# A change to a kernel

A Trainium2 kernel in Tile for eight cores. Each change is traced through the code before it is run; then its result is given, and at the end why.

## The inputs

From the reference program:

~~~python
kernel_name = 'mk_seq_postln_d1_jaxref_r8_9aef4d'
~~~

The reference program's inputs, by name, type and shape, before any split over the cores:

~~~text
L0_attn_x: bfloat16 [2, 2048, 128]
L0_attn_Wq: bfloat16 [128, 512]
L0_attn_Wk: bfloat16 [128, 512]
L0_attn_Wv: bfloat16 [128, 128]
L0_attn_Wb: bfloat16 [128, 4]
L0_attn_Wg: bfloat16 [128, 128]
L0_attn_Wo: bfloat16 [128, 128]
L0_attn_norm_w: bfloat16 [32]
L0_ffn_gate_w: bfloat16 [8, 128]
L0_ffn_w1: bfloat16 [8, 128, 448]
L0_ffn_w2: bfloat16 [8, 448, 128]
L0_ffn_w3: bfloat16 [8, 128, 448]
~~~

## The kernel

This version passes the check below.

~~~python
import numpy as np
import ml_dtypes
import concourse.bass as bass
from concourse import mybir
BF = mybir.dt.bfloat16
F32 = mybir.dt.float32
U32 = mybir.dt.uint32
U16 = mybir.dt.uint16
I32 = mybir.dt.int32
ACT = mybir.ActivationFunctionType
ALU = mybir.AluOpType
AX = mybir.AxisListType
NOSYNC = mybir.DependencyInfo(mybir.DependencyClass.NoSync, mybir.DependencyReason.DATA)
HEADS = ("core_b", "hbm")
N_EXP, F_DIM, CAP = 8, 448, 640.0
LEVELS = (2, 4, 8, 16, 32, 64)
def input_shard_spec():
    return {
        "L0_attn_Wq": (None, HEADS),
        "L0_attn_Wk": (None, HEADS),
        "L0_attn_Wv": (None, HEADS),
        "L0_attn_Wb": (None, HEADS),
        "L0_attn_Wg": (None, HEADS),
    }
def _bf(a):
    return np.ascontiguousarray(a, dtype=np.float32).astype(ml_dtypes.bfloat16)
def _tables():
    i = np.arange(128)
    row, col = i[:, None], i[None, :]
    up_incl = (row <= col).astype(np.float32)
    low1 = ((row == col + 1) & (col % 2 == 0))[:, 0::2]
    up1 = ((row == col - 1) & (col % 2 == 1))[:, 1::2]
    parts = {"up_incl": up_incl, "low1": low1, "up1": up1}
    for n in LEVELS:
        off = (row // n == col // n - 1) & ((col // n) % 2 == 1)
        parts["lv%d" % n] = off.reshape(128, 64 // n, 2, n)[:, :, 1, :].reshape(128, 64)
    parts["t16"] = (row // 16 == col // 16) & (row <= col)
    parts["ones16"] = row // 16 == np.arange(8)[None, :]
    offs, at = {}, 0
    for nm, p in parts.items():
        offs[nm] = (at, at + p.shape[1])
        at += p.shape[1]
    tab = np.concatenate([np.asarray(p, np.float32) for p in parts.values()], axis=1)
    k = np.arange(64)
    kr, kc, mc = k[:, None] // 8, k[:, None] % 8, col // 16
    less = np.stack([(kc < mc) | ((kc == mc) & (kr < r)) for r in range(8)])
    return tab, offs, less
def kernel(tc, ins, outs):
    nc = tc.nc
    x, out = ins["L0_attn_x"], outs[0]
    grp = [list(range(8))]
    pid = nc.sync.partition_id()
    bidx = nc.s_assert_within(pid >> 2, 0, 1)
    tab, coff, less = _tables()
    cdram = nc.inline_tensor(_bf(tab), name="consts_tbl")
    ldram = nc.inline_tensor(_bf(less), name="less_tbl")
    with (
        tc.sbuf_pool(name="per", bufs=1) as per,
        tc.sbuf_pool(name="wrk", bufs=2) as wrk,
        tc.sbuf_pool(name="ffn", bufs=3) as ffn,
    ):
        from contextlib import ExitStack
        pa = ExitStack()
        pF = pa.enter_context(tc.psum_pool(name="pF", bufs=3))
        pP1 = pa.enter_context(tc.psum_pool(name="pP1", bufs=1))
        pQ = pa.enter_context(tc.psum_pool(name="pQ", bufs=2))
        pS = pa.enter_context(tc.psum_pool(name="pS", bufs=1))
        warm = per.tile([128, 2], F32, name="warm")
        nc.vector.memset(warm[:], 0.0)
        nc.scalar.activation(warm[:, 0:1], warm[:, 1:2], ACT.Silu)
        wsrc = per.tile([128, 512], BF, name="wsrc")
        nc.vector.memset(wsrc[:], 0.0)
        wps = pQ.tile([128, 512], F32, name="wps", tag="Q")
        for i in range(9):
            nc.tensor.matmul(wps[:], lhsT=wsrc[:, 0:128], rhs=wsrc[:], start=True, stop=True)
        ident = per.tile([128, 128], BF, name="ident")
        nc.gpsimd.memset(ident[:], 0.0)
        nc.gpsimd.affine_select(ident[:], ident[:], pattern=[[-1, 128]], base=0, channel_multiplier=1, compare_op=ALU.not_equal, fill=1.0)
        xn = per.tile([128, 16, 128], BF, name="xn")
        wqk = per.tile([128, 2, 128], BF, name="wqk")
        wvgb = per.tile([128, 65], BF, name="wvgb")
        con = per.tile([128, tab.shape[1]], BF, name="con")
        nw16 = per.tile([128, 32], BF, name="nw16")
        nc.scalar.dma_start(out=wqk[:, 0, :], in_=ins["L0_attn_Wk"][:, :])
        nc.scalar.dma_start(out=con[:], in_=cdram[:, :])
        nc.gpsimd.dma_start(out=wvgb[:, 0:32], in_=ins["L0_attn_Wv"][:, :])
        nc.gpsimd.dma_start(out=wvgb[:, 32:64], in_=ins["L0_attn_Wg"][:, :])
        nc.gpsimd.dma_start(out=wvgb[:, 64:65], in_=ins["L0_attn_Wb"][:, :])
        nc.gpsimd.dma_start(out=nw16[:], in_=ins["L0_attn_norm_w"][:].unsqueeze(0).to_broadcast([128, 32]))
        for g in range(4):
            nc.sync.dma_start(
                out=xn[:, g * 4:(g + 1) * 4, :],
                in_=x[bass.ds(bidx, 1), g * 512:(g + 1) * 512, :].rearrange("o (c p) f -> p (o c) f", p=128),
            )
            if g == 0:
                nc.sync.dma_start(out=wqk[:, 1, :], in_=ins["L0_attn_Wq"][:, :])
        wo = per.tile([128, 128], BF, name="wo")
        nc.sync.dma_start(out=wo[:], in_=ins["L0_attn_Wo"][:, :])
        gw = per.tile([8, 128], BF, name="gw")
        nc.sync.dma_start(out=gw[:], in_=ins["L0_ffn_gate_w"][:, :])
        xr = per.tile([128, 2, 2, 128], BF, name="xr")
        for h in range(2):
            for b in range(2):
                nc.sync.dma_start(
                    out=xr[:, h, b, :],
                    in_=x[b].rearrange("(h c r t) f -> h r c t f", h=2, c=8, r=8)[h, bass.ds(pid, 1)].rearrange("o c t f -> (o c) t f"),
                )
        sless = per.tile([64, 128], BF, name="sless")
        nc.sync.dma_start(out=sless[:], in_=ldram[bass.ds(pid, 1)].rearrange("o k m -> (o k) m"))
        w1 = per.tile([128, 8, F_DIM], BF, name="w1")
        w3 = per.tile([128, 8, F_DIM], BF, name="w3")
        w2 = per.tile([128, 4, 8, 128], BF, name="w2")
        nc.gpsimd.memset(w2[64:128, :, 3, :], 0.0)
        nc.gpsimd.memset(w2[0:64, :, 4, :], 0.0)
        w2d = ins["L0_ffn_w2"]
        for p in range(4):
            nc.sync.dma_start(out=w1[:, 2 * p:2 * p + 2, :], in_=ins["L0_ffn_w1"][2 * p:2 * p + 2].rearrange("e m f -> m e f"))
            nc.sync.dma_start(out=w3[:, 2 * p:2 * p + 2, :], in_=ins["L0_ffn_w3"][2 * p:2 * p + 2].rearrange("e m f -> m e f"))
            nc.sync.dma_start(out=w2[:, p, 0:3, :], in_=w2d[2 * p, 0:384].rearrange("(j q) m -> q j m", q=128))
            nc.sync.dma_start(out=w2[0:64, p, 3, :], in_=w2d[2 * p, 384:448])
            nc.sync.dma_start(out=w2[64:128, p, 4, :], in_=w2d[2 * p + 1, 0:64])
            nc.sync.dma_start(out=w2[:, p, 5:8, :], in_=w2d[2 * p + 1, 64:448].rearrange("(j q) m -> q j m", q=128))
        w1f = w1[:].rearrange("m e f -> m (e f)")
        w3f = w3[:].rearrange("m e f -> m (e f)")
        def cst(nm):
            a, b = coff[nm]
            return con[:, a:b]
        TU, lvb = [], []
        for g in range(4):
            TU.append(per.tile([128, 2, 512], BF, name="TU%d" % g))
        for s in range(2):
            lvb.append(per.tile([128, 6, 512], BF, name="lvb%d" % s))
        def preset(ap, n, eng):
            eng.tensor_copy(ap.rearrange("p l (c f) -> p (l c) f", f=128), ident[:].unsqueeze(1).to_broadcast([128, n, 128]))
        preset(TU[0][:], 8, nc.vector)
        preset(TU[1][:], 8, nc.vector)
        preset(lvb[0][:], 24, nc.vector)
        preset(lvb[1][:], 24, nc.vector)
        nhalf = per.tile([128, 4], F32, name="nhalf")
        nc.gpsimd.memset(nhalf[:], -0.5)
        ones1 = per.tile([128, 1], BF, name="ones1")
        nc.gpsimd.memset(ones1[:], 1.0)
        nwb = per.tile([128, 32], F32, name="nwb")
        nc.gpsimd.tensor_copy(nwb[:], nw16[:])
        S_ps = pS.tile([128, 32], F32, name="S_ps")
        uO = pS.tile([128, 3, 4, 32], F32, name="uO")
        st = {"S": None, "prev": None}
        G = [dict() for _ in range(4)]
        def front(g):
            d = G[g]
            tp = pF.tile([128, 512], BF, name="tp", tag="F")
            for c in range(4):
                nc.tensor.transpose(tp[:, c * 128:(c + 1) * 128], xn[:, g * 4 + c, :], ident[:])
            xT = wrk.tile([128, 512], BF, name="xT")
            nc.vector.tensor_copy(xT[:], tp[:])
            pkT = pF.tile([128, 512], F32, name="pkT", tag="F")
            nc.tensor.matmul(pkT[:], lhsT=wqk[:, 0, :], rhs=xT[:], start=True, stop=True)
            pv = pF.tile([128, 280], F32, name="pv", tag="F")
            pv4 = pv[:, 0:260].rearrange("p (c f) -> p c f", c=4)
            for c in range(4):
                nc.tensor.matmul(pv4[:, c, :], lhsT=xT[:, c * 128:(c + 1) * 128], rhs=wvgb[:], start=True, stop=True)
            sq = wrk.tile([128, 512], BF, name="sq")
            nc.scalar.activation(sq[:], pkT[:], ACT.Square)
            kT = wrk.tile([128, 512], BF, name="kT")
            nc.scalar.copy(kT[:], pkT[:])
            for c in range(4):
                nc.tensor.matmul(pv[:, 264 + c:265 + c], lhsT=sq[:, c * 128:(c + 1) * 128], rhs=ones1[:], start=True, stop=True)
            bt = wrk.tile([128, 4], F32, name="bt")
            nc.scalar.activation(bt[:], pv4[:, :, 64], ACT.Tanh, scale=0.5)
            w = wrk.tile([128, 4], F32, name="w")
            nc.vector.tensor_scalar(w[:], pv[:, 264:268], 1e-12, None, ALU.add)
            nc.vector.tensor_scalar(bt[:], bt[:], 0.5, 0.5, ALU.mult, ALU.add)
            rec = wrk.tile([128, 4], F32, name="rec")
            nc.vector.reciprocal(rec[:], w[:])
            nd = wrk.tile([128, 4], F32, name="nd")
            nc.vector.scalar_tensor_tensor(nd[:], bt[:], -1.0, rec[:], ALU.mult, ALU.mult)
            pG = pF.tile([128, 4, 128], F32, name="pG", tag="F")
            for c in range(4):
                sl = slice(c * 128, (c + 1) * 128)
                nc.tensor.matmul(pG[:, c, :], lhsT=kT[:, sl], rhs=kT[:, sl], start=True, stop=True)
            Mi = wrk.tile([128, 512], BF, name="Mi", bufs=3)
            nc.vector.tensor_tensor(Mi[:].rearrange("p (c f) -> p c f", c=4), pG[:], nd[:].unsqueeze(2).to_broadcast([128, 4, 128]), ALU.mult)
            d["T"], d["U"] = TU[g][:, 0, :], TU[g][:, 1, :]
            l1 = pF.tile([128, 2, 4, 64], F32, name="l1", tag="F")
            for c in range(4):
                Mc = Mi[:, c * 128:(c + 1) * 128]
                nc.tensor.matmul(l1[:, 1, c, :], lhsT=Mc, rhs=ident[:].rearrange("p (k w) -> p k w", w=2)[:, :, 1], start=True, stop=True)
            for c in range(4):
                Mc = Mi[:, c * 128:(c + 1) * 128]
                nc.tensor.matmul(l1[:, 0, c, :], lhsT=ident[:], rhs=Mc.rearrange("p (k w) -> p k w", w=2)[:, :, 0], start=True, stop=True)
            nc.vector.copy_predicated(
                d["U"].rearrange("p (c k w) -> p c k w", c=4, w=2)[:, :, :, 1],
                cst("up1").bitcast(U16).unsqueeze(1).to_broadcast([128, 4, 64]), l1[:, 1])
            nc.vector.copy_predicated(
                d["T"].rearrange("p (c k w) -> p c k w", c=4, w=2)[:, :, :, 0],
                cst("low1").bitcast(U16).unsqueeze(1).to_broadcast([128, 4, 64]), l1[:, 0])
            d.update(kT=kT, Mi=Mi, xT=xT, pv4=pv4, bt=bt, w=w, nd=nd)
        def front2(g):
            d = G[g]
            kT, xT, pv4, bt, w, nd = (d[k] for k in ("kT", "xT", "pv4", "bt", "w", "nd"))
            y = wrk.tile([128, 4], F32, name="y")
            nc.gpsimd.tensor_tensor(y[:], w[:], nhalf[:], ALU.pow)
            nc.gpsimd.tensor_tensor(y[:], y[:], bt[:], ALU.mult)
            vt = per.tile([128, 4, 32], BF, name="vt%d" % g)
            nc.vector.tensor_tensor(vt[:], pv4[:, :, 0:32], y[:].unsqueeze(2).to_broadcast([128, 4, 32]), ALU.mult)
            sg = wrk.tile([128, 4, 32], F32, name="sg")
            nc.scalar.activation(sg[:], pv4[:, :, 32:64], ACT.Silu)
            pq = pF.tile([128, 512], F32, name="pq", tag="F")
            nc.tensor.matmul(pq[:], lhsT=wqk[:, 1, :], rhs=xT[:], start=True, stop=True)
            qT = per.tile([128, 512], BF, name="qT%d" % g)
            nc.scalar.activation(qT[:], pq[:], ACT.Copy, scale=float(128 ** -0.5))
            pk = pF.tile([128, 4, 128], F32, name="pk", tag="F")
            for c in range(4):
                nc.tensor.matmul(pk[:, c, :], lhsT=xT[:, c * 128:(c + 1) * 128], rhs=wqk[:, 0, :], start=True, stop=True)
            kt = per.tile([128, 4, 128], BF, name="kt%d" % g)
            nc.scalar.copy(kt[:], pk[:])
            kd = per.tile([128, 4, 128], BF, name="kd%d" % g)
            nc.gpsimd.tensor_tensor(kd[:], kt[:], nd[:].unsqueeze(2).to_broadcast([128, 4, 128]), ALU.mult)
            pP = pF.tile([128, 4, 128], F32, name="pP", tag="F")
            for c in range(4):
                sl = slice(c * 128, (c + 1) * 128)
                nc.tensor.matmul(pP[:, c, :], lhsT=kT[:, sl], rhs=qT[:, sl], start=True, stop=True)
            PT = per.tile([128, 4, 128], BF, name="PT%d" % g)
            nc.vector.tensor_tensor(PT[:], pP[:], cst("up_incl").unsqueeze(1).to_broadcast([128, 4, 128]), ALU.mult)
            px = pF.tile([128, 2, 2, 128], F32, name="px", tag="F")
            for q in range(2):
                ca, cb = slice(q * 256, q * 256 + 128), slice(q * 256 + 128, q * 256 + 256)
                nc.tensor.matmul(px[:, 0, q, :], lhsT=kT[:, cb], rhs=kT[:, ca], start=True, stop=True)
                nc.tensor.matmul(px[:, 1, q, :], lhsT=kT[:, ca], rhs=qT[:, cb], start=True, stop=True)
            Mx = per.tile([128, 2, 128], BF, name="Mx%d" % g)
            nc.vector.tensor_tensor(Mx[:], px[:, 0], nd[:].rearrange("p (q w) -> p q w", w=2)[:, :, 1:2].to_broadcast([128, 2, 128]), ALU.mult)
            Px = per.tile([128, 2, 128], BF, name="Px%d" % g)
            nc.scalar.copy(Px[:], px[:, 1])
            gwt = per.tile([128, 4, 32], F32, name="gwt%d" % g)
            nc.gpsimd.tensor_tensor(gwt[:], sg[:], nwb[:].unsqueeze(1).to_broadcast([128, 4, 32]), ALU.mult)
            d.update(kt=kt, kd=kd, vt=vt, qT=qT, PT=PT, gwt=gwt, Mx=Mx, Px=Px)
        def lv_views(g, li):
            d = G[g]
            n = LEVELS[li]
            def ck(ap, w):
                return ap.rearrange("p (c k w n) -> p c k w n", c=4, w=2, n=n)[:, :, :, w, :]
            def fl(ap, w):
                return ap.rearrange("p (k w n) -> p k w n", w=2, n=n)[:, :, w, :]
            return n, d["T"], d["U"], d["Mi"], lvb[g % 2][:, li, :], ck, fl
        def lv_a(g, li):
            n, T, U, Mi, P1, ck, fl = lv_views(g, li)
            p1 = pP1.tile([128, 4, 64], F32, name="p1", tag="P")
            for c in range(4):
                nc.tensor.matmul(p1[:, c, :].rearrange("p (k n) -> p k n", n=n), lhsT=Mi[:, c * 128:(c + 1) * 128], rhs=ck(U, 1)[:, c], start=True, stop=True)
            nc.vector.copy_predicated(
                ck(P1, 1),
                cst("lv%d" % n).bitcast(U16).rearrange("p (k n) -> p k n", n=n).unsqueeze(1).to_broadcast([128, 4, 64 // n, n]),
                p1[:].rearrange("p c (k n) -> p c k n", n=n))
        def lv_b(g, li):
            n, T, U, Mi, P1, ck, fl = lv_views(g, li)
            last = n == 64
            ptu = pQ.tile([128, 2, 256], F32, name="ptu", tag="Q")
            for c in range(4):
                nc.tensor.matmul(ptu[:, 1, c * 64:(c + 1) * 64].rearrange("p (k n) -> p k n", n=n), lhsT=T[:, c * 128:(c + 1) * 128], rhs=ck(P1, 1)[:, c], start=True, stop=True)
            for c in range(0, 4, 2 if last else 1):
                nc.tensor.matmul(ptu[:, 0, c * 64:(c + 1) * 64].rearrange("p (k n) -> p k n", n=n), lhsT=P1[:, c * 128:(c + 1) * 128], rhs=ck(T, 0)[:, c], start=True, stop=True)
            nc.scalar.copy(fl(U, 1), ptu[:, 1, :].rearrange("p (k n) -> p k n", n=n))
            if not last:
                nc.scalar.copy(fl(T, 0), ptu[:, 0, :].rearrange("p (k n) -> p k n", n=n))
            else:
                nc.scalar.copy(T.rearrange("p (c h) -> p c h", h=64)[:, 0::4], ptu[:, 0, :].rearrange("p (c h) -> p c h", h=64)[:, 0::2])
        def invert2(ga, gb):
            lv_a(ga, 0)
            lv_a(gb, 0)
            for li in range(6):
                lv_b(ga, li)
                if li < 5:
                    lv_a(ga, li + 1)
                lv_b(gb, li)
                if li < 5:
                    lv_a(gb, li + 1)
        def wmat(g):
            d = G[g]
            T, U, kd = d["T"], d["U"], d["kd"]
            ux = pQ.tile([128, 2, 2, 128], F32, name="ux", tag="Q")
            for q in range(2):
                nc.tensor.matmul(ux[:, 0, q, :], lhsT=d["Mx"][:, q, :], rhs=U[:, q * 256 + 128:q * 256 + 256], start=True, stop=True)
            p2 = wrk.tile([128, 2, 128], BF, name="p2")
            nc.scalar.copy(p2[:], ux[:, 0])
            for q in range(2):
                nc.tensor.matmul(ux[:, 1, q, :], lhsT=T[:, q * 256:q * 256 + 128], rhs=p2[:, q, :], start=True, stop=True)
            Ux = per.tile([128, 2, 128], BF, name="Ux%d" % g)
            nc.vector.tensor_copy(Ux[:], ux[:, 1])
            pW = pQ.tile([128, 4, 128], F32, name="pW", tag="Q")
            for c in range(4):
                nc.tensor.matmul(pW[:, c, :], lhsT=kd[:, c, :], rhs=U[:, c * 128:(c + 1) * 128], start=True, stop=c % 2 == 0)
                if c % 2:
                    nc.tensor.matmul(pW[:, c, :], lhsT=kd[:, c - 1, :], rhs=Ux[:, c // 2, :], start=False, stop=True)
            nW = per.tile([128, 4, 128], BF, name="nW%d" % g)
            nc.scalar.copy(nW[:], pW[:])
            d.update(nW=nW, Ux=Ux)
        def chain(g):
            d = G[g]
            kt, vt, qT, PT, Px, nW, U, Ux = (d[k] for k in ("kt", "vt", "qT", "PT", "Px", "nW", "U", "Ux"))
            o = 1 + g % 2
            def mm(dst, lhsT, rhs, start=False):
                return nc.tensor.matmul(dst, lhsT=lhsT, rhs=rhs, start=start, stop=True, skip_group_check=True)
            for c in range(4):
                m = mm(uO[:, 0, c, :], U[:, c * 128:(c + 1) * 128], vt[:, c, :], c == 0)
                if c == 0 and st["prev"] is not None:
                    tc.add_manual_dep(m.ins, st["prev"].ins.name, NOSYNC, reason="bank bits")
                if c % 2:
                    mm(uO[:, 0, c, :], Ux[:, c // 2, :], vt[:, c - 1, :])
            for q in range(2):
                a, b = 2 * q, 2 * q + 1
                first, last = g == 0 and q == 0, g == 3 and q == 1
                if not first:
                    for c in (a, b):
                        mm(uO[:, 0, c, :], nW[:, c, :], st["S"][:])
                u = wrk.tile([128, 2, 32], BF, name="u")
                nc.vector.tensor_copy(u[:], uO[:, 0, a:b + 1, :])
                if not last:
                    for c in (a, b):
                        mm(S_ps[:], kt[:, c, :], u[:, c - a, :], first and c == a)
                if not first:
                    for c in (a, b):
                        mm(uO[:, o, c, :], qT[:, c * 128:(c + 1) * 128], st["S"][:])
                mm(uO[:, o, a, :], PT[:, a, :], u[:, 0, :])
                mm(uO[:, o, b, :], Px[:, q, :], u[:, 0, :])
                st["prev"] = mm(uO[:, o, b, :], PT[:, b, :], u[:, 1, :])
                if not last:
                    S = wrk.tile([128, 32], BF, name="S_sb")
                    nc.vector.tensor_copy(S[:], S_ps[:])
                    st["S"] = S
        og = [per.tile([128, 8, 32], BF, name="og%d" % h) for h in range(2)]
        def headnorm(g):
            d = G[g]
            o = 1 + g % 2
            osq = wrk.tile([128, 4, 32], F32, name="osq")
            nc.scalar.activation(osq[:], uO[:, o], ACT.Square)
            oss = wrk.tile([128, 4], F32, name="oss")
            nc.vector.tensor_reduce(oss[:], osq[:], AX.X, ALU.add)
            ors = wrk.tile([128, 4], F32, name="ors")
            nc.vector.tensor_scalar(oss[:], oss[:], 1.0 / 32, 1e-5, ALU.mult, ALU.add)
            nc.gpsimd.tensor_tensor(ors[:], oss[:], nhalf[:], ALU.pow)
            t = wrk.tile([128, 4, 32], F32, name="ogt")
            nc.vector.tensor_tensor(t[:], uO[:, o], d["gwt"][:], ALU.mult)
            nc.vector.tensor_tensor(og[g // 2][:, (g % 2) * 4:(g % 2) * 4 + 4, :], t[:], ors[:].unsqueeze(2).to_broadcast([128, 4, 32]), ALU.mult)
        rec = []
        def a2a(h):
            rg = per.tile([128, 8, 32], BF, name="rg%d" % h)
            with tc.collective(replica_groups=grp, shared_outs=[rg[:]], sems=1) as cc:
                (s,) = cc.sems
                inc = cc.remote_dma_broadcast_einops(rg[:], og[h][:], remote_sem=s, rearrange="R (S t) c d -> S (c t) R d")
                cc.wait_inc(s, inc, acquire=[rg[:]])
            rec.append(rg)
        front(0)
        front(1)
        front2(0)
        invert2(0, 1)
        front2(1)
        preset(TU[2][:], 8, nc.gpsimd)
        preset(TU[3][:], 8, nc.gpsimd)
        front(2)
        front(3)
        wmat(0)
        chain(0)
        wmat(1)
        chain(1)
        headnorm(0)
        headnorm(1)
        a2a(0)
        front2(2)
        front2(3)
        invert2(2, 3)
        wmat(2)
        chain(2)
        headnorm(2)
        wmat(3)
        chain(3)
        headnorm(3)
        a2a(1)
        gT = per.tile([128, 8], BF, name="gT")
        tpg = pF.tile([128, 8], BF, name="tpg", tag="F")
        nc.tensor.transpose(tpg[:], gw[:], ident[0:8, 0:8])
        nc.vector.tensor_copy(gT[:], tpg[:])
        iot = per.tile([128, 8], F32, name="iot")
        nc.gpsimd.iota(iot[:], [[1, 8]], base=0, channel_multiplier=0, allow_small_or_imprecise_dtypes=True)
        ones64 = per.tile([64, 128], BF, name="ones64")
        nc.gpsimd.memset(ones64[:], 1.0)
        allts = []
        def ln_stats(src, nm):
            sts = wrk.tile([128, 2, 6], F32, name="lst")
            mv = wrk.tile([128, 2, 2], F32, name="lmv")
            rs = wrk.tile([128, 2], F32, name="lrs")
            for b in range(2):
                nc.vector.bn_stats(sts[:, b, :], src[:, b, :])
            for b in range(2):
                nc.vector.bn_aggr(mv[:, b, :], sts[:, b, :])
            ve = wrk.tile([128, 2], F32, name="lve")
            nc.vector.tensor_scalar(ve[:], mv[:, :, 1], 1e-5, None, ALU.add)
            nc.gpsimd.tensor_tensor(rs[:], ve[:], nhalf[:, 0:2], ALU.pow)
            return mv, rs
        def pre(h, pool, tag):
            rg = rec[h]
            tpo = pool.tile([128, 256], BF, name="tpo", tag=tag)
            for b in range(2):
                nc.tensor.transpose(tpo[:, b * 128:(b + 1) * 128], rg[:, b * 4:(b + 1) * 4, :].rearrange("p r d -> p (r d)"), ident[:])
            oT = wrk.tile([128, 256], BF, name="oT")
            nc.vector.tensor_copy(oT[:], tpo[:])
            pY = pool.tile([128, 2, 128], F32, name="pY", tag=tag)
            for b in range(2):
                nc.tensor.matmul(pY[:, b, :], lhsT=oT[:, b * 128:(b + 1) * 128], rhs=wo[:], start=True, stop=True)
            z = wrk.tile([128, 2, 128], F32, name="z")
            nc.vector.tensor_tensor(z[:], pY[:], xr[:, h], ALU.add)
            mv, rs = ln_stats(z, "a")
            x1b = per.tile([128, 2, 128], BF, name="x1b%d" % h)
            x1 = per.tile([128, 2, 128], F32, name="x1_%d" % h)
            for b in range(2):
                nc.vector.tensor_scalar(x1b[:, b, :], z[:, b, :], mv[:, b, 0:1], rs[:, b:b + 1], ALU.subtract, ALU.mult)
            tpx = pool.tile([128, 256], BF, name="tpx", tag=tag)
            for b in range(2):
                nc.tensor.transpose(tpx[:, b * 128:(b + 1) * 128], x1b[:, b, :], ident[:])
            x1T = per.tile([128, 256], BF, name="x1T%d" % h)
            nc.vector.tensor_copy(x1T[:], tpx[:])
            return (x1, x1b), x1T
        def router(h, x1T, pool, tag):
            pl = pool.tile([128, 2, 8], F32, name="pl", tag=tag)
            for b in range(2):
                nc.tensor.matmul(pl[:, b, :], lhsT=x1T[:, b * 128:(b + 1) * 128], rhs=gT[:], start=True, stop=True)
            lg = wrk.tile([128, 2, 8], F32, name="lg")
            nc.vector.tensor_copy(lg[:], pl[:])
            top = wrk.tile([128, 2, 8], F32, name="top")
            tix = wrk.tile([128, 2, 8], U32, name="tix")
            for b in range(2):
                nc.vector.max(top[:, b, :], lg[:, b, :])
                nc.vector.max_index(tix[:, b, :], top[:, b, :], lg[:, b, :])
            tif = wrk.tile([128, 2, 8], F32, name="tif")
            nc.vector.tensor_copy(tif[:], tix[:])
            mk = wrk.tile([128, 2, 8], F32, name="mk")
            mk2 = wrk.tile([128, 2, 8], F32, name="mk2")
            iob = iot[:].unsqueeze(1).to_broadcast([128, 2, 8])
            nc.vector.tensor_tensor(mk[:], iob, tif[:, :, 0:1].to_broadcast([128, 2, 8]), ALU.is_equal)
            nc.vector.tensor_tensor(mk2[:], iob, tif[:, :, 1:2].to_broadcast([128, 2, 8]), ALU.is_equal)
            mkb = wrk.tile([128, 16], BF, name="mkb")
            nc.vector.tensor_tensor(mkb[:], mk[:].rearrange("p b e -> p (b e)"), mk2[:].rearrange("p b e -> p (b e)"), ALU.add)
            ptt = pool.tile([8, 16], F32, name="ptt", tag=tag)
            nc.tensor.matmul(ptt[:], lhsT=cst("ones16"), rhs=mkb[:], start=True, stop=True)
            tot = wrk.tile([8, 16], BF, name="tot")
            nc.vector.tensor_copy(tot[:], ptt[:])
            allt = per.tile([64, 16], BF, name="allt%d" % h)
            with tc.collective(replica_groups=grp, shared_outs=[allt[:]], sems=1) as cc:
                (s,) = cc.sems
                inc = cc.remote_dma_broadcast_einops(allt[:], tot[:], remote_sem=s, repeat="R p f -> S (R p) f")
                cc.wait_inc(s, inc, acquire=[allt[:]])
            allts.append(allt)
            nc.vector.tensor_tensor(lg[:], lg[:], top[:, :, 0:1].to_broadcast([128, 2, 8]), ALU.subtract)
            ex = wrk.tile([128, 2, 8], F32, name="ex")
            th = wrk.tile([128, 2, 8], F32, name="th")
            nc.scalar.activation(th[:], lg[:], ACT.Tanh, scale=0.5)
            nc.vector.tensor_scalar(ex[:], th[:], -1.0, 1.0, ALU.mult, ALU.add)
            nc.vector.reciprocal(ex[:], ex[:])
            nc.vector.scalar_tensor_tensor(ex[:], th[:], 1.0, ex[:], ALU.add, ALU.mult)
            den = wrk.tile([128, 2], F32, name="den")
            nc.vector.tensor_reduce(den[:], ex[:], AX.X, ALU.add)
            nc.vector.reciprocal(den[:], den[:])
            nc.vector.tensor_tensor(ex[:], ex[:], mkb[:].rearrange("p (b e) -> p b e", b=2), ALU.mult)
            nc.vector.tensor_tensor(ex[:], ex[:], den[:].unsqueeze(2).to_broadcast([128, 2, 8]), ALU.mult)
            pc = pool.tile([128, 16], F32, name="pc", tag=tag)
            nc.tensor.matmul(pc[:], lhsT=cst("t16"), rhs=mkb[:], start=True, stop=False)
            for i in range(h):
                nc.tensor.matmul(pc[:], lhsT=ones64[:], rhs=allts[i][:], start=False, stop=False)
            nc.tensor.matmul(pc[:], lhsT=sless[:], rhs=allt[:], start=False, stop=True)
            kp = wrk.tile([128, 16], F32, name="kp")
            nc.vector.tensor_scalar(kp[:], pc[:], CAP, None, ALU.is_le)
            pe = per.tile([128, 2, 8], F32, name="pe%d" % h)
            nc.vector.tensor_tensor(pe[:], ex[:], kp[:].rearrange("p (b e) -> p b e", b=2), ALU.mult)
            return pe
        def experts(h, x1, x1T, gate, bank, pyp):
            acc, res = x1
            py = None
            for i in range(14):
                pool, tag = bank(i)
                h1 = pool.tile([128, 2, 256], F32, name="h1", tag=tag)
                for a in range(2):
                    t = 2 * i + a
                    nc.tensor.matmul(h1[:, a, :], lhsT=w1f[:, t * 128:(t + 1) * 128], rhs=x1T[:], start=True, stop=True)
                sl = ffn.tile([128, 2, 256], BF, name="sl")
                nc.scalar.activation(sl[:], h1[:], ACT.Silu)
                pool, tag = bank(i + 1)
                h3 = pool.tile([128, 2, 256], F32, name="h3", tag=tag)
                for a in range(2):
                    t = 2 * i + a
                    nc.tensor.matmul(h3[:, a, :], lhsT=w3f[:, t * 128:(t + 1) * 128], rhs=x1T[:], start=True, stop=True)
                ac = ffn.tile([128, 2, 256], BF, name="ac")
                nc.vector.tensor_tensor(ac[:], h3[:], sl[:], ALU.mult)
                for a in range(2):
                    t = 2 * i + a
                    p, j = t // 7, t % 7
                    if j == 0:
                        py = pyp.tile([128, 2, 2, 128], F32, name="py")
                    for slot in ([j] if j < 3 else [3, 4] if j == 3 else [j + 1]):
                        e = slot // 4
                        for b in range(2):
                            nc.tensor.matmul(
                                py[:, e, b, :], lhsT=ac[:, a, b * 128:(b + 1) * 128], rhs=w2[:, p, slot, :],
                                start=j == 0 and b == 0, stop=slot in (3, 7), skip_group_check=True)
                    if j == 6:
                        pe = gate()
                        for e in range(2):
                            k = 2 * p + e
                            if p == 3:
                                for b in range(2):
                                    nc.vector.scalar_tensor_tensor(acc[:, b, :], py[:, e, b, :], pe[:, b, k:k + 1], acc[:, b, :], ALU.mult, ALU.add)
                            else:
                                gy = ffn.tile([128, 2, 128], F32, name="gy")
                                for b in range(2):
                                    nc.scalar.activation(gy[:, b, :], py[:, e, b, :], ACT.Copy, scale=pe[:, b, k:k + 1])
                                nc.gpsimd.tensor_tensor(acc[:], gy[:], (res if k == 0 else acc)[:], ALU.add)
        def finish(h, x1):
            mv, rs = ln_stats(x1, "b")
            fin = per.tile([128, 2, 128], BF, name="fin%d" % h)
            for b in range(2):
                nc.vector.tensor_scalar(fin[:, b, :], x1[:, b, :], mv[:, b, 0:1], rs[:, b:b + 1], ALU.subtract, ALU.mult)
            buf = nc.dram_tensor("gath%d" % h, [2, 8, 8, 16, 128], BF)
            with tc.collective(replica_groups=grp, shared_outs=[buf[:]], sems=1) as cc:
                (s,) = cc.sems
                inc = 0
                for b in range(2):
                    inc += cc.remote_dma_broadcast_einops(buf[b], fin[:, b, :], remote_sem=s, repeat="R (c t) f -> S c R t f", sizes={"c": 8, "t": 16})
                cc.wait_inc(s, inc, acquire=[buf[:]])
            nc.sync.dma_start(
                out=out[:, h * 1024:(h + 1) * 1024, :].rearrange("b (x y) f -> b x (y f)", x=16),
                in_=buf.rearrange("b c r t f -> b (c r t f)").rearrange("b (x y) -> b x y", x=16),
            )
        x1_0, x1T_0 = pre(0, pF, "F")
        pe0 = router(0, x1T_0, pF, "F")
        pa.close()
        with (
            tc.psum_pool(name="ph", bufs=5, reuse_waits="tile") as ph,
            tc.psum_pool(name="py", bufs=1, reuse_waits="tile") as pyp,
            tc.psum_pool(name="pm", bufs=2, reuse_waits="tile") as pm,
        ):
            x1_1, x1T_1 = pre(1, pm, "m")
            pe1 = router(1, x1T_1, pm, "m")
            experts(0, x1_0, x1T_0, lambda: pe0, lambda i: (ph, "h"), pyp)
            finish(0, x1_0[0])
            experts(1, x1_1, x1T_1, lambda: pe1, lambda i: (ph, "h"), pyp)
            finish(1, x1_1[0])
~~~

## The check

Each version is built for the chip and then run in the instruction-level simulator with its race detector on. The run must end, and the outputs must be finite and agree with the reference within bounds. A version can fail by a data race, a semaphore race, a deadlock, NaN or inf, wrong values, a read of memory that it has not written, or a refusal by the build. The simulator fills memory that was never written with NaN and refuses most reads of bytes that still belong to an earlier tile. Tile gives a tile its slot at its first write; tiles of one tag take their slots in the order in which the code first writes them, while other ready work may be reordered; a deadlock over slots is found when the kernel is built.

## Change 1, to the kernel above

~~~diff
--- before.py
+++ after.py
@@ -61,8 +61,8 @@
     ):
         from contextlib import ExitStack
         pa = ExitStack()
-        pF = pa.enter_context(tc.psum_pool(name="pF", bufs=3))
-        pP1 = pa.enter_context(tc.psum_pool(name="pP1", bufs=1))
+        pF = pa.enter_context(tc.psum_pool(name="pF", bufs=2))
+        pP1 = pa.enter_context(tc.psum_pool(name="pP1", bufs=2))
         pQ = pa.enter_context(tc.psum_pool(name="pQ", bufs=2))
         pS = pa.enter_context(tc.psum_pool(name="pS", bufs=1))
         warm = per.tile([128, 2], F32, name="warm")
@@ -128,7 +128,7 @@
         TU, lvb = [], []
         for g in range(4):
             TU.append(per.tile([128, 2, 512], BF, name="TU%d" % g))
-        for s in range(2):
+        for s in range(4):
             lvb.append(per.tile([128, 6, 512], BF, name="lvb%d" % s))
         def preset(ap, n, eng):
             eng.tensor_copy(ap.rearrange("p l (c f) -> p (l c) f", f=128), ident[:].unsqueeze(1).to_broadcast([128, n, 128]))
@@ -151,37 +151,42 @@
             tp = pF.tile([128, 512], BF, name="tp", tag="F")
             for c in range(4):
                 nc.tensor.transpose(tp[:, c * 128:(c + 1) * 128], xn[:, g * 4 + c, :], ident[:])
-            xT = wrk.tile([128, 512], BF, name="xT")
+            xT = per.tile([128, 512], BF, name="xT%d" % g)
             nc.vector.tensor_copy(xT[:], tp[:])
-            pkT = pF.tile([128, 512], F32, name="pkT", tag="F")
+            pkT = pQ.tile([128, 512], F32, name="pkT", tag="Q")
             nc.tensor.matmul(pkT[:], lhsT=wqk[:, 0, :], rhs=xT[:], start=True, stop=True)
-            pv = pF.tile([128, 280], F32, name="pv", tag="F")
-            pv4 = pv[:, 0:260].rearrange("p (c f) -> p c f", c=4)
-            for c in range(4):
-                nc.tensor.matmul(pv4[:, c, :], lhsT=xT[:, c * 128:(c + 1) * 128], rhs=wvgb[:], start=True, stop=True)
             sq = wrk.tile([128, 512], BF, name="sq")
             nc.scalar.activation(sq[:], pkT[:], ACT.Square)
-            kT = wrk.tile([128, 512], BF, name="kT")
+            kT = per.tile([128, 512], BF, name="kT%d" % g)
             nc.scalar.copy(kT[:], pkT[:])
-            for c in range(4):
-                nc.tensor.matmul(pv[:, 264 + c:265 + c], lhsT=sq[:, c * 128:(c + 1) * 128], rhs=ones1[:], start=True, stop=True)
-            bt = wrk.tile([128, 4], F32, name="bt")
-            nc.scalar.activation(bt[:], pv4[:, :, 64], ACT.Tanh, scale=0.5)
-            w = wrk.tile([128, 4], F32, name="w")
-            nc.vector.tensor_scalar(w[:], pv[:, 264:268], 1e-12, None, ALU.add)
-            nc.vector.tensor_scalar(bt[:], bt[:], 0.5, 0.5, ALU.mult, ALU.add)
+            pv = pP1.tile([128, 280], F32, name="pv", tag="P")
+            pv4 = pv[:, 0:260].rearrange("p (c f) -> p c f", c=4)
+            for c in range(4):
+                nc.tensor.matmul(pv4[:, c, :], lhsT=xT[:, c * 128:(c + 1) * 128], rhs=wvgb[:], start=True, stop=True)
+            for c in range(4):
+                nc.tensor.matmul(pv[:, 260 + c:261 + c], lhsT=sq[:, c * 128:(c + 1) * 128], rhs=ones1[:], start=True, stop=True)
+            pvs = per.tile([128, 280], F32, name="pvs%d" % g)
+            nc.scalar.copy(pvs[:, 0:264], pv[:, 0:264])
+            pv4 = pvs[:, 0:260].rearrange("p (c f) -> p c f", c=4)
+            bt = per.tile([128, 4], F32, name="bt%d" % g)
+            nc.scalar.activation(bt[:], pvs[:, 0:260].rearrange("p (c f) -> p c f", c=4)[:, :, 64], ACT.Tanh, scale=0.5)
+            w = per.tile([128, 4], F32, name="wss%d" % g)
+            nc.vector.tensor_scalar(w[:], pv[:, 260:264], 1e-12, None, ALU.add)
             rec = wrk.tile([128, 4], F32, name="rec")
             nc.vector.reciprocal(rec[:], w[:])
-            nd = wrk.tile([128, 4], F32, name="nd")
-            nc.vector.scalar_tensor_tensor(nd[:], bt[:], -1.0, rec[:], ALU.mult, ALU.mult)
+            nd2 = per.tile([128, 4], F32, name="nd2%d" % g)
+            nc.vector.scalar_tensor_tensor(nd2[:], bt[:], 1.0, rec[:], ALU.add, ALU.mult)
+            nd = per.tile([128, 4], F32, name="nd%d" % g)
+            nc.gpsimd.tensor_scalar(nd[:], nd2[:], -0.5, None, ALU.mult)
+            nc.gpsimd.tensor_scalar(bt[:], bt[:], 0.5, 0.5, ALU.mult, ALU.add)
             pG = pF.tile([128, 4, 128], F32, name="pG", tag="F")
             for c in range(4):
                 sl = slice(c * 128, (c + 1) * 128)
                 nc.tensor.matmul(pG[:, c, :], lhsT=kT[:, sl], rhs=kT[:, sl], start=True, stop=True)
-            Mi = wrk.tile([128, 512], BF, name="Mi", bufs=3)
-            nc.vector.tensor_tensor(Mi[:].rearrange("p (c f) -> p c f", c=4), pG[:], nd[:].unsqueeze(2).to_broadcast([128, 4, 128]), ALU.mult)
+            Mi = per.tile([128, 512], BF, name="Mi%d" % g)
+            nc.vector.scalar_tensor_tensor(Mi[:].rearrange("p (c f) -> p c f", c=4), pG[:], -0.5, nd2[:].unsqueeze(2).to_broadcast([128, 4, 128]), ALU.mult, ALU.mult)
             d["T"], d["U"] = TU[g][:, 0, :], TU[g][:, 1, :]
-            l1 = pF.tile([128, 2, 4, 64], F32, name="l1", tag="F")
+            l1 = pQ.tile([128, 2, 4, 64], F32, name="l1", tag="Q")
             for c in range(4):
                 Mc = Mi[:, c * 128:(c + 1) * 128]
                 nc.tensor.matmul(l1[:, 1, c, :], lhsT=Mc, rhs=ident[:].rearrange("p (k w) -> p k w", w=2)[:, :, 1], start=True, stop=True)
@@ -202,7 +207,7 @@
             nc.gpsimd.tensor_tensor(y[:], w[:], nhalf[:], ALU.pow)
             nc.gpsimd.tensor_tensor(y[:], y[:], bt[:], ALU.mult)
             vt = per.tile([128, 4, 32], BF, name="vt%d" % g)
-            nc.vector.tensor_tensor(vt[:], pv4[:, :, 0:32], y[:].unsqueeze(2).to_broadcast([128, 4, 32]), ALU.mult)
+            nc.gpsimd.tensor_tensor(vt[:], pv4[:, :, 0:32], y[:].unsqueeze(2).to_broadcast([128, 4, 32]), ALU.mult)
             sg = wrk.tile([128, 4, 32], F32, name="sg")
             nc.scalar.activation(sg[:], pv4[:, :, 32:64], ACT.Silu)
             pq = pF.tile([128, 512], F32, name="pq", tag="F")
@@ -241,7 +246,7 @@
                 return ap.rearrange("p (c k w n) -> p c k w n", c=4, w=2, n=n)[:, :, :, w, :]
             def fl(ap, w):
                 return ap.rearrange("p (k w n) -> p k w n", w=2, n=n)[:, :, w, :]
-            return n, d["T"], d["U"], d["Mi"], lvb[g % 2][:, li, :], ck, fl
+            return n, d["T"], d["U"], d["Mi"], lvb[g][:, li, :], ck, fl
         def lv_a(g, li):
             n, T, U, Mi, P1, ck, fl = lv_views(g, li)
             p1 = pP1.tile([128, 4, 64], F32, name="p1", tag="P")
@@ -261,23 +266,20 @@
                 nc.tensor.matmul(ptu[:, 0, c * 64:(c + 1) * 64].rearrange("p (k n) -> p k n", n=n), lhsT=P1[:, c * 128:(c + 1) * 128], rhs=ck(T, 0)[:, c], start=True, stop=True)
             nc.scalar.copy(fl(U, 1), ptu[:, 1, :].rearrange("p (k n) -> p k n", n=n))
             if not last:
-                nc.scalar.copy(fl(T, 0), ptu[:, 0, :].rearrange("p (k n) -> p k n", n=n))
+                (nc.vector.tensor_copy if (g + li) % 4 == 0 else nc.scalar.copy)(fl(T, 0), ptu[:, 0, :].rearrange("p (k n) -> p k n", n=n))
             else:
                 nc.scalar.copy(T.rearrange("p (c h) -> p c h", h=64)[:, 0::4], ptu[:, 0, :].rearrange("p (c h) -> p c h", h=64)[:, 0::2])
-        def invert2(ga, gb):
-            lv_a(ga, 0)
-            lv_a(gb, 0)
-            for li in range(6):
-                lv_b(ga, li)
-                if li < 5:
-                    lv_a(ga, li + 1)
-                lv_b(gb, li)
-                if li < 5:
-                    lv_a(gb, li + 1)
+        def invert():
+            seq = [(g, li) for li in range(6) for g in range(4)]
+            for i in range(len(seq) + 2):
+                if i < len(seq):
+                    lv_a(*seq[i])
+                if i >= 2:
+                    lv_b(*seq[i - 2])
         def wmat(g):
             d = G[g]
             T, U, kd = d["T"], d["U"], d["kd"]
-            ux = pQ.tile([128, 2, 2, 128], F32, name="ux", tag="Q")
+            ux = pF.tile([128, 2, 2, 128], F32, name="ux", tag="F")
             for q in range(2):
                 nc.tensor.matmul(ux[:, 0, q, :], lhsT=d["Mx"][:, q, :], rhs=U[:, q * 256 + 128:q * 256 + 256], start=True, stop=True)
             p2 = wrk.tile([128, 2, 128], BF, name="p2")
@@ -286,7 +288,7 @@
                 nc.tensor.matmul(ux[:, 1, q, :], lhsT=T[:, q * 256:q * 256 + 128], rhs=p2[:, q, :], start=True, stop=True)
             Ux = per.tile([128, 2, 128], BF, name="Ux%d" % g)
             nc.vector.tensor_copy(Ux[:], ux[:, 1])
-            pW = pQ.tile([128, 4, 128], F32, name="pW", tag="Q")
+            pW = pP1.tile([128, 4, 128], F32, name="pW", tag="P")
             for c in range(4):
                 nc.tensor.matmul(pW[:, c, :], lhsT=kd[:, c, :], rhs=U[:, c * 128:(c + 1) * 128], start=True, stop=c % 2 == 0)
                 if c % 2:
@@ -340,7 +342,7 @@
             nc.gpsimd.tensor_tensor(ors[:], oss[:], nhalf[:], ALU.pow)
             t = wrk.tile([128, 4, 32], F32, name="ogt")
             nc.vector.tensor_tensor(t[:], uO[:, o], d["gwt"][:], ALU.mult)
-            nc.vector.tensor_tensor(og[g // 2][:, (g % 2) * 4:(g % 2) * 4 + 4, :], t[:], ors[:].unsqueeze(2).to_broadcast([128, 4, 32]), ALU.mult)
+            nc.gpsimd.tensor_tensor(og[g // 2][:, (g % 2) * 4:(g % 2) * 4 + 4, :], t[:], ors[:].unsqueeze(2).to_broadcast([128, 4, 32]), ALU.mult)
         rec = []
         def a2a(h):
             rg = per.tile([128, 8, 32], BF, name="rg%d" % h)
@@ -349,32 +351,23 @@
                 inc = cc.remote_dma_broadcast_einops(rg[:], og[h][:], remote_sem=s, rearrange="R (S t) c d -> S (c t) R d")
                 cc.wait_inc(s, inc, acquire=[rg[:]])
             rec.append(rg)
-        front(0)
-        front(1)
-        front2(0)
-        invert2(0, 1)
-        front2(1)
-        preset(TU[2][:], 8, nc.gpsimd)
-        preset(TU[3][:], 8, nc.gpsimd)
-        front(2)
-        front(3)
+        for s in (2, 3):
+            preset(TU[s][:], 8, nc.gpsimd)
+            preset(lvb[s][:], 24, nc.gpsimd)
+        for g in range(4):
+            front(g)
+        invert()
+        for g in range(4):
+            front2(g)
         wmat(0)
-        chain(0)
         wmat(1)
-        chain(1)
-        headnorm(0)
-        headnorm(1)
-        a2a(0)
-        front2(2)
-        front2(3)
-        invert2(2, 3)
-        wmat(2)
-        chain(2)
-        headnorm(2)
-        wmat(3)
-        chain(3)
-        headnorm(3)
-        a2a(1)
+        for g in range(4):
+            chain(g)
+            if g < 2:
+                wmat(g + 2)
+            headnorm(g)
+            if g % 2:
+                a2a(g // 2)
         gT = per.tile([128, 8], BF, name="gT")
         tpg = pF.tile([128, 8], BF, name="tpg", tag="F")
         nc.tensor.transpose(tpg[:], gw[:], ident[0:8, 0:8])
~~~

### Trace

1. The hunks in order.
 - Pools: `pF` 3→2 slots, `pP1` 1→2.
 - `lvb` grows from two tiles to four.
 - `front`: `xT`, `kT`, `bt`, `w`, `nd`, `Mi` become per-g tiles, with new `pvs` and `nd2`. `pkT` and `l1` move to tag "Q", `pv` to tag "P", and the sum-of-squares columns to 260..263. `nd` and the affine on `bt` go to GpSimd, and `Mi` uses `nd2`.
 - `front2`: `vt` goes to GpSimd.
 - `lv_views`: index `lvb[g]`.
 - `lv_b`: some T copies go to VectorE.
 - `invert` replaces `invert2`.
 - `wmat`: `ux` to "F", `pW` to "P".
 - `headnorm`: the last product goes to GpSimd.
 - The schedule is rewritten.

2. PSUM space. `pF` 2 + `pP1` 2 + `pQ` 2 + `pS` two tiles (`S_ps`, `uO`) = 8 banks, the same 8 as 3+1+2+2. `pv` is 280·4 = 1120 B, `pW` and `ux` 2048 B; each fits one bank. After `pa.close()` the later pools take 5+1+2 = 8, untouched.

3. SBUF space. The growth per partition is two `lvb` (2·6144 B), plus, for four g, `xT`, `kT`, `Mi` (3072 B), `pvs` (1120 B) and four small tiles, about 17 KB, less the removed `wrk` slots. The big old items are w1, w3, w2 (22.5 KB), `TU` 8 KB, `lvb` 12 KB, `xn` 4 KB, and per-g tiles of about 7.4 KB each. With `wrk` and `ffn` the total stays well under the 208 KiB usable.

4. Names. Could new `per` names share a slot? "nd2%d" gives nd20..nd23 and "nd%d" gives nd0..nd3, all distinct. "wss%d" avoids the tile "w1". "kT%d" and "kt%d" differ in case, and "x1T%d" differs from "xT%d". No two tiles share a tag by accident.

5. `front` data for g=0. `pv4` first views `pv[:, 0:260]`; four matmuls write 65 columns each, 0..259. Four more write 260..263 from `sq`. All have start=True in one bank. A start clears bits, not data, as the Trainium skill's PSUM page states, and every group is one matmul, so no sum is lost. The copy `pvs[:, 0:264]` reads exactly the 264 written columns; 264..279 of `pvs` are unwritten, and no line reads them.

6. Then `pv4 = pvs[:, 0:260]...` is rebound before `d.update(... pv4=pv4 ...)`. Does `front2` on GpSimd touch PSUM? `vt` reads `pv4`, now an SBUF view, with `y` in SBUF, so the operand is legal. `sg` also reads `pvs`. `headnorm`'s moved product reads `t` and `ors`, both SBUF, writing `og`; the VectorE line before it still takes `uO`. `kd` already writes bf16 from a GpSimd product.

7. Arithmetic. Old: bt = 0.5·tanh+0.5, nd = −bt·rec. New: nd2 = (tanh+1)·rec, nd = −0.5·nd2 = −bt·rec. `Mi` = (pG·−0.5)·nd2 = pG·nd, with one PSUM input and one SBUF input. `bt` is rewritten in place on GpSimd after `nd2` reads it on VectorE; Tile tracks that write-after-read, so the tanh is not overwritten early. `y` later multiplies by the finished beta, and `w` is not altered. Values match.

8. Bank sharing between engines. `pv` is read by ScalarE (`pvs`) and VectorE (`w`); `ptu` by ScalarE (U half) and now, where (g+li)%4 is 0, by VectorE (T half). The skill calls simultaneous reads of one bank a collision. Tile serializes any same-bank pair of two engines within a tensor, and each pair sits in one tile. The T and U destinations are disjoint halves of `TU[g]`.

9. `invert` by hand. seq[0..3] are level 2 for g=0..3, seq[4] is (0, li 1). Step i=0: lv_a(0,0); i=1: lv_a(1,0); i=2: lv_a(2,0), lv_b(0,0); i=3: lv_a(3,0), lv_b(1,0); i=4: lv_a(0,1), lv_b(2,0). Is U of g=0 at level 0 done before lv_a(0,1) reads it? lv_b(g,li) is at 4li+g+2 and lv_a(g,li+1) at 4li+g+4, so yes in code order, and the tile dependency carries it. Middle: i=14 gives lv_a(2,3), lv_b(0,3). Tail: i=24 runs lv_b(2,5), i=25 lv_b(3,5). All 24 of each run.

10. `P1` is `lvb[g][:, li, :]`, one region per (g, li). `lvb[2]` and `lvb[3]` are preset on GpSimd by `preset(lvb[s][:], 24, nc.gpsimd)`, written ahead of `front`; shape 6·4 = 24 blocks of 128. `TU[2]` and `TU[3]` are preset there too, before `front(2)` predicates into them. No identity block is missing.

11. Slot cycles. Tag "F": tp, pG per front; pq, pk, pP, px per front2; then ux, tpg, tpo and so on. Can two holders each need a third? Each is drained by a copy, product, add or comparison that needs no other F tile; `ux` is held across `p2`, whose path needs no other F tile. Tag "Q": wps, then pkT, l1 four times, then ptu. `l1` needs `Mi`, which needs `pG` and `pkT`'s copies, both earlier. Tag "P": four pv, p1 24 times, pW four. `pv` needs `sq` from `pkT`, allocated earlier. p1 of step i+2 waits for the p1 of step i, drained by its own predicated copy. ptu waits only for earlier ptu drains. Every wait points backward in code order, so no cycle forms.

12. `wrk` rotation. Values that must live across all four fronts and `invert` are xT, kT, Mi, bt, w, nd and pvs; all are `per` now. `sq` and `rec` end inside `front`, `y` and `sg` inside `front2`. Nothing held in two slots is needed by a third.

13. Chain. wmat(0), wmat(1) precede chain(0); wmat(2) comes after chain(0), wmat(3) after chain(1), so `nW` and `Ux` exist before chain(2) and chain(3). chain(g)'s first matmul clears `uO`'s bits; `st["prev"]` orders it after the preceding chain's last matmul. headnorm(0) reads `uO[:, 1]`; chain(1) uses plane 2 and chain(2) rewrites plane 1 later, tracked. Clearing bits does not alter data awaiting headnorm. `st["S"]` follows g=0..3 unchanged.

14. Exchange. `if g % 2: a2a(g // 2)` gives a2a(0) after headnorm(1) and a2a(1) after headnorm(3), when all 8 blocks of each `og` are written. The GpSimd writer of `og` is followed by a Tile dependency into the collective. Its semaphores and counts are untouched.

15. Weighing. No fault was found. The riskiest access is the GpSimd read of `pv4` in `front2`, illegal had it stayed in PSUM; the line `pv4 = pvs[:, 0:260].rearrange(...)` closes it. Second is the two-engine drain of `ptu`, closed by per-bank serialization. The residual doubt is a builder rule on `nc.gpsimd.tensor_scalar`, against which the Trainium skill says nothing. The forecast is a pass.

Verdict before the run: it passes the check (chance of passing: 88 in 100).

### Result

The version passed the check.

## Why change 1 passed

A near version deadlocked:

~~~text
concourse.bass_interp.DeadlockException: Deadlock detected!
Tile w1_299 (needed by I-300, InstTensorScalarPtr from kernel.py::174) is waiting for a slot of tag 'w1' (without tag= or offset=, a tile's tag is its name) of pool 'per' (bufs=1); all of that tag's slots are held by w1_171.
If the tiles on a line above must be live at the same time, raise bufs= for their tag or give some of them another tag.
Core 0, ins I-302, InstReciprocal from kernel.py::176 deadlocked waiting for instruction I-300, InstTensorScalarPtr from kernel.py::174 to complete in instruction I-302
[cut]
~~~

From that version to this one (the hunks that bear on the fault; 9 others are left out):

~~~diff
--- before.py
+++ after.py
@@ -160,22 +160,24 @@
             kT = per.tile([128, 512], BF, name="kT%d" % g)
             nc.scalar.copy(kT[:], pkT[:])
-            pv = pF.tile([128, 280], F32, name="pv", tag="F")
+            pv = pP1.tile([128, 280], F32, name="pv", tag="P")
             pv4 = pv[:, 0:260].rearrange("p (c f) -> p c f", c=4)
             for c in range(4):
                 nc.tensor.matmul(pv4[:, c, :], lhsT=xT[:, c * 128:(c + 1) * 128], rhs=wvgb[:], start=True, stop=True)
             for c in range(4):
-                nc.tensor.matmul(pv[:, 264 + c:265 + c], lhsT=sq[:, c * 128:(c + 1) * 128], rhs=ones1[:], start=True, stop=True)
+                nc.tensor.matmul(pv[:, 260 + c:261 + c], lhsT=sq[:, c * 128:(c + 1) * 128], rhs=ones1[:], start=True, stop=True)
             pvs = per.tile([128, 280], F32, name="pvs%d" % g)
-            nc.scalar.copy(pvs[:, 0:268], pv[:, 0:268])
+            nc.scalar.copy(pvs[:, 0:264], pv[:, 0:264])
             pv4 = pvs[:, 0:260].rearrange("p (c f) -> p c f", c=4)
             bt = per.tile([128, 4], F32, name="bt%d" % g)
-            nc.scalar.activation(bt[:], pv4[:, :, 64], ACT.Tanh, scale=0.5)
-            w = per.tile([128, 4], F32, name="w%d" % g)
-            nc.vector.tensor_scalar(w[:], pvs[:, 264:268], 1e-12, None, ALU.add)
+            nc.scalar.activation(bt[:], pvs[:, 0:260].rearrange("p (c f) -> p c f", c=4)[:, :, 64], ACT.Tanh, scale=0.5)
+            w = per.tile([128, 4], F32, name="wss%d" % g)
+            nc.vector.tensor_scalar(w[:], pv[:, 260:264], 1e-12, None, ALU.add)
             rec = wrk.tile([128, 4], F32, name="rec")
             nc.vector.reciprocal(rec[:], w[:])
-            nc.vector.tensor_scalar(bt[:], bt[:], 0.5, 0.5, ALU.mult, ALU.add)
+            nd2 = per.tile([128, 4], F32, name="nd2%d" % g)
+            nc.vector.scalar_tensor_tensor(nd2[:], bt[:], 1.0, rec[:], ALU.add, ALU.mult)
             nd = per.tile([128, 4], F32, name="nd%d" % g)
-            nc.vector.scalar_tensor_tensor(nd[:], bt[:], -1.0, rec[:], ALU.mult, ALU.mult)
+            nc.gpsimd.tensor_scalar(nd[:], nd2[:], -0.5, None, ALU.mult)
+            nc.gpsimd.tensor_scalar(bt[:], bt[:], 0.5, 0.5, ALU.mult, ALU.add)
             pG = pF.tile([128, 4, 128], F32, name="pG", tag="F")
             for c in range(4):
~~~

The place that could most easily break is the move of per-group values into `per`, where `bufs=1` and, by the message, an untagged tile's tag is its name. `w` had been `wrk.tile([128, 4], F32, name="w")`, a different pool and tag, which protected the passing kernel. The near version wrote `per.tile([128, 4], F32, name="w%d" % g)`. At g = 1 that name is "w1", already the name of the expert weight tile `w1 = per.tile([128, 8, F_DIM], BF, name="w1")`.

The message says so: w1_299, needed by the TensorScalarPtr I-300, waits for the one slot of 'w1', held by w1_171. From the code, w1_171 is the weight tile. `experts` reads it last, and that work depends on `front(1)`, so the slot is never freed. The Reciprocal I-302 then waits for I-300. "w2" and "w3" would collide likewise.

`name="wss%d" % g` gives wss0 to wss3, which no other tile uses. The remaining new names are also distinct, and the other differences printed do not touch that tag. The rule that decides comes from the message, and the code shows the name clash.

On a chip. No chip run of this version is shown, and a pass in the simulator leaves that open.

The trace in hindsight. The forecast was right. Step 4 decided it: "“wss%d” avoids the tile “w1”" is the line the near version lacked. Step 11 went through PSUM tags only, so step 4 alone closes the slots of `per`. Step 15 ranked the `pv4` read as riskiest, while the near run shows the name was the nearer danger.

Step 8 is false in one case: "where (g+li)%4 is 0, by VectorE" does not hold at g = 3, li = 5, where the sum is 8 but the `last` branch uses `nc.scalar.copy`; no conclusion changes. Step 11's "ptu waits only for earlier ptu drains" is false for the first two `ptu` tiles, which take the tag "Q" slots last held by `pkT` and `l1` of `front(3)`; those drains also come earlier in code order, so no cycle arises.

The result settles step 15's doubt about `nc.gpsimd.tensor_scalar` for the build and simulator only. Step 3 formed no complete space total, and the build accepted the space.

To carry over. When per-iteration tiles move from a rotating pool to a `bufs=1` pool under formatted names, expand each name over the loop and compare it with every existing name in that pool, since for tiles without tag= or offset= an equal name means a shared slot.
